# Gated cross-attention with shared and top-two expert feed-forward layers

A Trainium2 kernel in raw Bass, and a series of changes to it. Each change is traced through the code, then its result is given.

The kernel runs gated cross-attention over 16 batches, then a feed-forward part with one shared expert and eight routed experts on 1792 tokens. fp32 operands are split into fp16 high and low parts, so that the tensor engine forms most such products in three passes. The shared expert works on seven tiles of 256 tokens. DVE meanwhile picks two experts per token and computes destination rows, and Pool scatters each row of `xpair` twice into `x_sent`. SP then loads tile after tile back transposed, each expert's tiles run in a runtime loop between values read from `tile_of`, and results are scattered to `y_back`. Engines are ordered by hand-written semaphores, among them `in_w2` and `w2_lo` around the weight buffer `w2s`, and `h_mm`, `h_split`, `y_mm` and `y_made` around the hidden and output tiles.

## The inputs

The reference program's inputs, by name, type and shape:

~~~text
x: float32 [16, 112, 256]
ctx_1024: float32 [16, 375, 256]
fside_BxSxS2_0: float32 [16, 112, 375]
mask_BxSxS2_ik1: int32 [16, 112, 375]
g_xattn: float32 [1]
g_ffn: float32 [1]
L0_xattn_wq_k: float32 [256, 256]
L0_xattn_wq_b: float32 [256]
L0_xattn_wk_k: float32 [256, 256]
L0_xattn_wk_b: float32 [256]
L0_xattn_wv_k: float32 [256, 256]
L0_xattn_wv_b: float32 [256]
L0_xattn_wo_k: float32 [256, 256]
L0_xattn_wo_b: float32 [256]
L0_ffn_norm_weight: float32 [256]
L0_ffn_router_w: float32 [8, 256]
L0_ffn_sw1: float32 [256, 1024]
L0_ffn_sb1: float32 [1024]
L0_ffn_sw2: float32 [1024, 256]
L0_ffn_sb2: float32 [256]
L0_ffn_ew1: float32 [8, 256, 1024]
L0_ffn_eb1: float32 [8, 1024]
L0_ffn_ew2: float32 [8, 1024, 256]
L0_ffn_eb2: float32 [8, 256]
~~~

## The kernel

This version passes the check below. Parts that the changes do not touch are left out, as marked.

~~~python
from contextlib import ExitStack
import concourse.bass as bass
from concourse import mybir
F32, F16, I32 = mybir.dt.float32, mybir.dt.float16, mybir.dt.int32
ALU = mybir.AluOpType
ACT = mybir.ActivationFunctionType
AX = mybir.AxisListType
P = 128
B, S, D = 16, 112, 256
S2, H = 375, 16
DH = D // H
T = B * S
NT = T // P
NTP = 8
KC = 3
KP = S2 // KC
ND = D // P
E, F = 8, 1024
NF = F // P
W2_CUTS = 4
TILE = 256
ST = T // TILE
RT = (2 * T + E * (TILE - 1)) // TILE
ZEROS = B - 4
ZT = -(-(RT + 2) // ZEROS)
ROWS = ZT * ZEROS * TILE
assert ROWS >= (RT + 2) * TILE
WORDS = 4
LINE = 32
RW = -(-(2 * D + WORDS) // LINE) * LINE
YPAD = 4
YROWS = YPAD + 2 * T
SMALLS = 10
PROBS = 8
BIAS_TILES = 2
LEAD = 4
QB = 4
QC = B // QB
Q_TILES = [range(-(-c * QB * S // P), -(-(c + 1) * QB * S // P)) for c in range(QC)]
FIRST, OTHERS = slice(0, Q_TILES[0].stop), slice(Q_TILES[0].stop, NT)
W_ORDER = (1, 0, 2, 3)
HI, LO = 0, 1
PASSES = ((HI, HI), (HI, LO), (LO, HI))
QUAD = 4
ORDER = [h + d for h in range(0, H, 2 * QUAD) for d in (0, 2, 4, 6, 1, 3, 5, 7)]
SLOT = 64
STACK = 3 * DH
PAIR = SLOT + STACK
AT = 2 * QUAD
S2P = KC * P
BACK = 2
LN_EPS, RMS_EPS = 1e-5, 1e-8
BIG = 3.0e38
DOUBLES = NT // 2
PJ_FROM = 11
def flamingo_block(nc, x, ctx, gp, mask, g_xattn, g_ffn, wq, bq, wk, bk, wv, bv, wo, bo, nw, router,
                   sw1, sb1, sw2, sb2, ew1, eb1, ew2, eb2, out):
    x_rows = x.rearrange("b s d -> (b s) d")
    out_rows = out.rearrange("b s d -> (b s) d")
    k_scratch = nc.dram_tensor("k_scratch", (B, H, STACK, S2), F16, kind="Internal").ap()
    q_scratch = nc.dram_tensor("q_scratch", (H, STACK, T), F16, kind="Internal").ap()
    x_sent = nc.dram_tensor("x_sent", (ROWS, RW), F16, kind="Internal").ap()
    y_back = nc.dram_tensor("y_back", (YROWS, D), F32, kind="Internal").ap()
    with ExitStack() as st:
        def sb(name, shape, dt):
            return st.enter_context(nc.sbuf_tensor(name, shape, dt))
        def sem(name):
            return st.enter_context(nc.semaphore(name))
        x_sb = sb("x_sb", [P, NT, D], F32)
        xnT = sb("xnT", [P, 2, ND, T], F16)
        oT = xnT
        x2T = xnT
        qT_all = sb("qT", [P, max(2 * ND * T, NT * RW)], F16)
        qT = qT_all[:, 0:2 * ND * T].rearrange("p (a b t) -> p a b t", a=2, b=ND)
        xpair = qT_all[:, 0:NT * RW].rearrange("p (i c) -> p i c", i=NT)
        xwords = qT_all[:, 0:NT * RW].bitcast(F32).rearrange("p (i c) -> p i c", i=NT)[:, :, D:D + 2]
        arena = sb("arena", [P, H // 2 * T // 2], F32)
        QW = 2 * H * P // 2
        qb_words = arena[:, 0:QW]
        qb = qb_words.bitcast(F16).rearrange("p (a j e t) -> p a j e t", a=2, j=H // 2, e=2)
        probsT = arena[0:KP, QW:QW + AT * KC * S].rearrange("p (n c q) -> p n c q", n=AT, c=KC)
        hid32 = arena[:, 0:NF * TILE].rearrange("p (f n) -> p f n", f=NF)
        hid = arena[:, NF * TILE:2 * NF * TILE].bitcast(F16).rearrange("p (a f n) -> p a f n", a=2, f=NF)
        back = arena[:, 0:NT * 2 * D].rearrange("p (i c d) -> p i c d", i=NT, c=2)
        ARENA, XN2 = H // 2 * T // 2, H // 2 * T // 2 - 9 * D
        assert XN2 >= QW + AT * KC * S and (NT - 9) * D <= QW
        xn2 = [arena[:, at:at + D] for at in ((XN2 + i * D) % ARENA for i in range(NT))]
        kst_all = sb("kst", [P, H * S2], F16)
        kst = kst_all[:, :].rearrange("p (a j k) -> p a j k", a=2, j=H // 2)
        kT = sb("kT", [P, 2, ND, S2], F16)
        ctx_in = sb("ctx_in", [KP, 2, KC, D], F32)
        ctx_pair = sb("ctx_pair", [KP, 2, KC, D], F16)
        ctxT = sb("ctxT", [P, 2, ND, S2P], F16)
        mask_in = sb("mask_in", [S, 2, S2], I32)
        neg = sb("neg", [S, 2, S2], F32)
# ... lines 96 to 99 left out
        XT = 2 * ND * TILE
        xT = probs_all[:, :].bitcast(F16)[:, 0:2 * XT]
        negmax = sb("negmax", [S, 2, H], F32)
        rowsum = sb("rowsum", [S, 2, H], F32)
# ... lines 104 to 106 left out
        o32 = sb("o32", [P, ND, S], F32)
        wpair = sb("wpair", [P, 4, 2, ND, D], F16)
        bcol_in = sb("bcol_in", [4, P], F32)
        bcol = sb("bcol", [P, 4], F32)
        BV_ROWS = (0, 32)
        bv_in = sb("bv_in", [BV_ROWS[1] + 1, D], F32)
        bv_high = sb("bv_high", [BV_ROWS[1] + 1, D], F16)
        bv_rows = sb("bv_rows", [P, D], F16)
        bv_ones = sb("bv_ones", [P, P], F16)
        bo_bc = sb("bo_bc", [P, D], F32)
        nw_bc = sb("nw_bc", [P, D], F32)
        b1 = sb("b1", [P, NF, E + 1], F32)
        sb2_bc = sb("sb2_bc", [P, D], F32)
        b2_bc = kst_all[:, :].bitcast(F32)[:, 0:E * D].rearrange("p (e d) -> p e d", e=E)
        r_in = sb("r_in", [E, D], F32)
        routerT = sb("routerT", [P, 2, ND, E], F16)
        gates = sb("gates", [P, 2], F32)
        ident = sb("ident", [P, P], F32)
        ident16 = sb("ident16", [P, P], F16)
        tri = sb("tri", [P, P], F16)
        ones16 = sb("ones16", [P, P], F16)
        stats = sb("stats", [P, NT, 6], F32)
        mv = sb("mv", [P, NT, 2], F32)
        nrm = sb("nrm", [P, 8, NT], F32)
        rt = sb("rt", [P, 6, NT, E], F32)
        order = sb("order", [P, E], F32)
        before = sb("before", [P, 2, NTP + NT, E], F32)
        top = sb("top", [P, 10, NT], F32)
        count16 = sb("count16", [P, 3, NT, E], F16)
        est = sb("est", [P, 6, E + E], F32)
        est_i = sb("est_i", [P, 2, E], I32)
        tile_of = sb("tile_of", [P, E + 2], I32)
        token_row = sb("token_row", [P, NT], I32)
        words_in = sb("words_in", [P, TILE // P, WORDS], F16)
        words = words_in[:, :, :].bitcast(F32)
        dest = sb("dest", [P, TILE // P], I32)
        slots = sb("slots", [P, 2, NT], I32)
        w1s = sb("w1s", [P, ND, F], F32)
        w2s = sb("w2s", [P, NF, D], F32)
        wstage = w2s[:, :, :].rearrange("p (n c) d -> p n c d", n=4)
        b1_in = w1s[0:E + 1, 0]
        w1 = sb("w1", [P, 2, 2, ND, F], F16)
        w2 = sb("w2", [P, 2, 2, NF, D], F16)
        PAD = 2 * DH
        values_pad = [w[0:KP, 1].rearrange("p a n c -> p (a n c)").bitcast(F32)[:, 0:KC * (H + 1) * PAD].rearrange(
            "p (c n) -> p c n", c=KC) for w in (w1, w2)]
        xn = w1[:, 0].rearrange("p a c f -> p (a c f)").bitcast(F32).rearrange("p (i d) -> p i d", d=D)
        NX = 2 * ND * F // 2 // D
        y_sb = sb("y_sb", [P, TILE // P, D], F32)
        zero = y_sb[:, :, :].rearrange("p a d -> p (a d)").bitcast(F16)
        ps = st.enter_context(nc.psum_tensor("ps", [P, 8, 512], F32))
        SC, PT, OB, PR = (0, 1), (2, 3), (4, 5), (6, 7)
        PJ = (4, 6, 7)
# ... lines 160 to 173 left out
        bo_made, resid = sem("bo_made"), sem("resid")
        neg_made, bias_rows, ctx_pad = sem("neg_made"), sem("bias_rows"), sem("ctx_pad")
        ctx_hi, ctx_lo = sem("ctx_hi"), sem("ctx_lo")
        prep_mm, prep_act, prep_lo = sem("prep_mm"), sem("prep_act"), sem("prep_lo")
# ... lines 178 to 205 left out
        SC_FREE, PROBS_FREE, PT_FREE, AT_FREE, O_FREE, Y_FREE = 2, PROBS, 2, 2, 2, 16 * TILE // P
        def bank(n, rows, cols):
            return ps[0:rows, n, 0:cols]
        POOL_HEADS = (2, 6, 8, 12)
        NPOOL, NDVE = len(POOL_HEADS), H - len(POOL_HEADS)
        def by_pool(n):
            return sum(m <= n for m in POOL_HEADS)
        def by_dve(n):
            return n + 1 - by_pool(n)
        CTX0, CTX1, GP, KEYS0, KEYS1, VALUES2, VALUES01 = range(7)
        def prep_bank(p, use):
            return PR[(p + use) % 2]
        def turned_ctx(k, at):
            return ps[:, at, 0:KC * P].bitcast(F16).rearrange("p (a c n) -> p a c n", a=2, c=KC)
        def turned_sums(at):
            return ps[:, at, 256:256 + ND * S].rearrange("p (c q) -> p c q", c=ND)
        @block.sync
        def _(sp):
            w_of = (wq, wk, wv, wo)
            def load_x(n):
                tiles = slice(Q_TILES[n].start, Q_TILES[n].stop)
                rows = slice(tiles.start * P, tiles.stop * P)
                sp.dma_start(x_sb[:, tiles], x_rows[rows].rearrange("(i p) d -> p i d", p=P)).then_inc(in_x[n], 16)
            def load_attention_weights(n):
                sp.dma_start(wstage[:, n], w_of[n].rearrange("(c p) n -> p c n", p=P)).then_inc(in_w[n], 16)
            def load_context(b, p):
                sp.dma_start(ctx_in[:, p], ctx[bass.ds(b, 1)].rearrange("a (c p) d -> p (a c) d", p=KP)).then_inc(in_ctx[p], 16)
            def load_mask(b, p):
                sp.dma_start(mask_in[:, p], mask[bass.ds(b, 1)].rearrange("a q k -> q (a k)")).then_inc(in_mask[p], 16)
            def load_group_prob(b, p):
                sp.dma_start(gp_in[:, p], gp[bass.ds(b, 1)].rearrange("a q k -> q (a k)")).then_inc(in_gp[p], 16)
            load_x(0)
            load_attention_weights(W_ORDER[0])
# ... lines 239 to 280 left out
            def load_up(e):
                if e > 0:
                    sp.wait_ge(w1_lo, e + 1)
                sp.dma_start(w1s[:, :, :], ew1[e].rearrange("(c p) f -> p c f", p=P)).then_inc(in_w1, 16)
            def load_down(e):
                if e > 0:
                    sp.wait_ge(w2_lo, 1 + W2_CUTS * e)
                sp.dma_start(w2s[:, :, :], ew2[e].rearrange("(c p) d -> p c d", p=P)).then_inc(in_w2, 16)
# ... lines 289 to 296 left out
            def load_queries(b, p):
                for par in range(2):
                    sp.dma_start(qb[par * SLOT:par * SLOT + STACK, p, :, par, 0:S],
                                 q_scratch[:, :, bass.ds(b * S, S)].rearrange("(j e) r t -> e r j t", e=2)[par]).then_inc(q_in[p], 16)
            store_queries(0)
            for m in range(ND):
# ... lines 303 to 309 left out
            def send_zeros(t):
                sp.dma_start(x_sent[bass.ds(t * ZT * TILE, ZT * TILE)].rearrange("(a p) c -> p a c", p=P),
                             zero[:, 0:RW].unsqueeze(1).to_broadcast([P, ZT * TILE // P, RW])).then_inc(z_done, 16)
            def next_context(t, p):
                next_t = sp.compute_val(t + 1)
                sp.wait_ge(in_x[0], 16)
                sp.wait_ge(ctx_lo, next_t)
                load_context(t + 2, p)
            def next_mask(t, p):
                next_t = sp.compute_val(t + 1)
                sp.wait_ge(in_x[0], 16)
                sp.wait_ge(neg_made, next_t)
                load_mask(t + 2, p)
# ... lines 323 to 356 left out
            for c in range(2, QC):
                sp.wait_ge(q_out[c], 64)
            with sp.Fori(QC // 2, B // 2 - 2) as i:
                step(2 * i + 1, 1)
                step(2 * i + 2, 0)
            send_zeros(B - 5)
            step(B - 3, 1, False)
            step(B - 2, 0, False)
            sp.wait_ge(w1_lo, 1)
            sp.wait_ge(w2_lo, 1)
            load_up(0)
            load_down(0)
            sp.wait_ge(av_made, H // QUAD * B + AT_FREE)
            sp.dma_start(b2_bc, eb2.partition_broadcast(P)).then_inc(in_b2, 16)
            load_up(1)
            load_down(1)
            def load_turned(r):
                to = sp.compute_val((r & 1) * XT)
                sp.dma_start_transpose(xT[:, bass.ds(to, XT)].rearrange("p (k n) -> p k n", n=TILE),
                                       x_sent[bass.ds(r * TILE, TILE), 0:2 * D]).then_inc(xT_in, 16)
            def load_words(r):
                sp.dma_start(words_in[:, :, :], x_sent[bass.ds(r * TILE, TILE), 2 * D:2 * D + WORDS].rearrange("(a p) c -> p a c", p=P)).then_inc(words_sent, 16)
            sp.wait_ge(scattered, 16 * 2 * NT)
            load_turned(0)
            load_words(0)
            sp.wait_ge(xT_in, 16)
            load_turned(1)
            sp.wait_ge(tiles_made, 1)
            end = sp.value_load(tile_of[0:1, 0:1], min_val=0, max_val=RT)
            for e in range(E):
                first = end
                if e + 2 < E:
                    load_up(e + 2)
                    load_down(e + 2)
                end = sp.value_load(tile_of[0:1, e + 1:e + 2], min_val=e + 1, max_val=RT)
                with sp.Fori(first, end) as r:
                    used, landed, named = sp.compute_val(NF * r + NF * (ST + 1)), sp.compute_val(16 * r + 32), sp.compute_val(2 * r + 1)
                    sp.wait_ge(in_x[0], 16)
                    sp.wait_ge(h_mm, used)
                    sp.wait_ge(in_x[0], 16)
                    sp.wait_ge(xT_in, landed)
                    load_turned(r + 2)
                    sp.wait_ge(in_x[0], 16)
                    sp.wait_ge(dest_cmp, named)
                    load_words(r + 1)
            turned, sent = sp.compute_val(end * 16 + 32), sp.compute_val(end * 16 + 16)
            sp.wait_ge(in_x[0], 16)
            sp.wait_ge(xT_in, turned)
            sp.wait_ge(in_x[0], 16)
            sp.wait_ge(words_sent, sent)
            done = sp.compute_val(end * Y_FREE + Y_FREE)
            sp.wait_ge(in_x[0], 16)
            sp.wait_ge(y_out, done)
            for n in range(NT // BACK):
                sp.dma_start(back[:, n * BACK:(n + 1) * BACK].rearrange("p i c d -> p i (c d)"),
# ... lines 412 to 419 left out
        def _(pool):
# ... lines 421 to 426 left out
            pool.memset(ones16[:, :], 1.0).then_inc(consts, 1)
            pool.wait_ge(consts, 4)
            for w in (w1, w2):
                pool.memset(w[:, 1].rearrange("p a n c -> p (a n c)").bitcast(F32), 0.0).then_inc(pad_zero, 1)
            pool.wait_ge(pad_zero, 2)
            pool.memset(kst_all[32:64].bitcast(F32), 0.0).then_inc(gap_zero, 1)
            pool.wait_ge(gap_zero, 1)
            pool.memset(qb_words, 0.0).then_inc(gap_zero, 1)
            pool.memset(ctxT[:, :, :, S2:S2P], 0.0).then_inc(ctx_pad, 1)
            pool.memset(qT_all[:, 2 * ND * T:], 0.0).then_inc(ctx_pad, 1)
            pool.memset(bv_rows[:, :], 0.0).then_inc(bias_rows, 1)
            pool.memset(bv_ones[:, :], 0.0).then_inc(bias_rows, 1)
            pool.wait_ge(bias_rows, 2)
            for n, row in enumerate(BV_ROWS):
                pool.memset(bv_ones[row:row + 1], 1.0).then_inc(bias_rows, 1)
                pool.wait_ge(bias_rows, n + 3)
            def make_neg(b, p, n):
                loaded = pool.compute_val(16 * n)
                pool.wait_ge(consts, 4)
                pool.wait_ge(in_mask[p], loaded)
                pool.tensor_scalar(neg[:, p], mask_in[:, p], 1.0e9, -1.0e9, ALU.mult, ALU.add).then_inc(neg_made, 1)
            def context_high(b, p, n, turned, chunks):
                loaded = pool.compute_val(16 * n)
                pool.wait_ge(consts, 4)
                pool.wait_ge(in_ctx[p], loaded)
                if turned is not None:
                    pool.wait_ge(prep_mm, turned)
                pool.tensor_copy(ctx_pair[:, HI, chunks], ctx_in[:, p, chunks]).then_inc(ctx_hi, chunks.stop - chunks.start)
            def context_low(b, p):
                now = pool.compute_val(KC * b + KC)
                pool.wait_ge(consts, 4)
                pool.wait_ge(ctx_hi, now)
                pool.tensor_tensor(ctx_pair[:, LO], ctx_in[:, p], ctx_pair[:, HI], ALU.subtract).then_inc(ctx_lo, 1)
# ... lines 460 to 465 left out
            pool.wait_ge(sent_zero, 1)
            for a in range(TILE // P):
                pool.dma_start(y_back[2 * a:2 * a + 2], y_sb[0:2, 0]).then_inc(y_out, 16)
            pool.memset(tri[:, :], 0.0).then_inc(consts, 1)
# ... lines 470 to 503 left out
            SPLIT_FROM, W_CUTS = B - 5, 4
# ... lines 505 to 555 left out
            for t in range(QC + 1):
                step(t, t % 2, t // 2 + 1, (t + 1) // 2 + 1, first=t == 0)
            with pool.Fori(QC // 2, SPLIT_FROM // 2) as i:
                step(2 * i + 1, 1, i + 1, i + 2)
                step(2 * i + 2, 0, i + 2, i + 2)
# ... lines 561 to 564 left out
            def split_down(n, p):
                pool.wait_ge(in_w2, 16 * n + 16)
                for k in range(W2_CUTS):
                    cut = slice(k * NF // W2_CUTS, (k + 1) * NF // W2_CUTS)
                    pool.tensor_copy(w2[:, p, HI, cut], w2s[:, cut]).then_inc(w2_hi, 1)
                    pool.wait_ge(w2_hi, 2 + W2_CUTS * (n - 1) + k)
                    pool.tensor_tensor(w2[:, p, LO, cut], w2s[:, cut], w2[:, p, HI, cut], ALU.subtract).then_inc(w2_lo, 1)
# ... lines 572 to 578 left out
                pool.tensor_tensor(xn2[i], xn2[i], nw_bc[:, :], ALU.mult).then_inc(n2_made, 1)
            pool.tensor_copy(xwords[:, :, 0], token_row[:, :]).then_inc(word_made, 1)
            pool.wait_ge(word_made, 2)
            pool.wait_ge(n2_hi[0], DOUBLES)
            pool.wait_ge(n2_lo, NT)
            pool.wait_ge(slot_made, 1)
            pool.wait_ge(z_done, 16 * ZEROS)
            for i in range(NT):
                for j in range(2):
                    pool.indirect_dma_start(x_sent[:, :], bass.IndirectOffsetOnAxis(ap=slots[:, j, i:i + 1], axis=0),
                                            xpair[:, i], None).then_inc(scattered, 16)
            pool.wait_ge(h_split, NF // 2 * (ST - 2))
            split_down(1, 1)
            pool.wait_ge(tiles_made, 1)
            for e in range(E):
                first = pool.value_load(tile_of[0:1, e:e + 1], min_val=e, max_val=RT)
                end = pool.value_load(tile_of[0:1, e + 1:e + 2], min_val=e + 1, max_val=RT)
                if e + 1 < E:
                    summed = pool.compute_val(2 * first + 2 * ST)
                    pool.wait_ge(consts, 4)
                    pool.wait_ge(y_mm, summed)
                    split_down(e + 2, e % 2)
                with pool.Fori(first, end) as r:
                    made = pool.compute_val(2 * r + 2 * ST + 4)
                    pool.wait_ge(consts, 4)
                    pool.wait_ge(y_made, made)
                    for a in range(TILE // P):
                        pool.indirect_dma_start(y_back[:, :], bass.IndirectOffsetOnAxis(ap=dest[:, a:a + 1], axis=0),
                                                y_sb[:, a], None).then_inc(y_out, 16)
        @block.scalar
        def _(act):
            def weights_high(n):
                act.wait_ge(in_w[n], 16)
                act.activation(wpair[:, n, HI], wstage[:, n], ACT.Copy, scale=0.25 if n == 0 else 1.0).then_inc(w_hi, 1)
            def turned_high(tiles):
                for i in tiles:
                    act.wait_ge(xn_T, i + 1)
                    act.activation(xnT[:, HI, :, i * P:(i + 1) * P], bank(i % 4, P, D).rearrange("p (c t) -> p c t", c=ND),
                                   ACT.Copy).then_inc(xn_hi, 1)
            def queries_high(c):
                for m in range(ND):
                    act.wait_ge(q_mm, ND * c + m + 1)
                    act.activation(qT[:, HI, m, c * QB * S:(c + 1) * QB * S], bank(OB[m], P, QB * S), ACT.Identity,
                                   bias=bcol[:, m:m + 1]).then_inc(q_hi, 1)
# ... lines 623 to 648 left out
            def head_columns(p, first, end):
                return values_pad[p][:, first:end, 0:H * PAD].rearrange("p c (h e) -> p c h e", h=H)[:, :, :, DH:PAD]
            def take_sums(t, at):
                act.wait_ge(rT_mm, t + 1)
                act.wait_ge(o_read, t + O_FREE)
                act.activation(rT[:, :, :], turned_sums(at), ACT.Copy).then_inc(rT_made, 1)
# ... lines 655 to 685 left out
            act.wait_ge(small_T, 3)
            act.activation(b1[:, :, :], bank(PT[0], P, NF * (E + 1)).rearrange("p (f e) -> p f e", f=NF), ACT.Copy).then_inc(small_out, 1)
            act.activation(routerT[:, HI], bank(PT[1], P, ND * E).rearrange("p (c e) -> p c e", c=ND), ACT.Copy).then_inc(small_out, 1)
            act.activation(gates[:, :], gates[:, :], ACT.Tanh).then_inc(act_gave, 1)
            def copy_probs(t, n):
                act.wait_ge(pt_made, 16 * t + n + 1 + PROBS_FREE)
                act.wait_ge(av_made, H // QUAD * t + n // QUAD - 1 + AT_FREE)
                act.activation(probsT[:, n % AT], bank(PT[n % 2], KP, KC * S).rearrange("p (c q) -> p c q", c=KC), ACT.Copy).then_inc(pt_copied, 1)
            PIECES = {4: KEYS0, 6: KEYS1, 10: VALUES2, 14: VALUES01}
# ... lines 695 to 719 left out
            def center(tiles):
                for i in tiles:
                    act.wait_ge(x2_mean, i + 1)
                    act.activation(xn2[i], x_sb[:, i], ACT.Identity, bias=mv[:, i, 0:1], scale=-1.0).then_inc(n2_centered, 1)
            def normal_high(i):
                act.wait_ge(n2_made, i + 1)
                act.activation(xpair[:, i, 0:D], xn2[i], ACT.Copy, scale=nrm[:, 2, i:i + 1]).then_inc(n2_hi[0], 1)
            def turned(j):
                act.wait_ge(n2_T, 2 * j + 2)
                act.activation(x2T[:, :, :, 2 * j * P:2 * (j + 1) * P].rearrange("p a c t -> p (a c) t"),
                               ps[:, j % 4].bitcast(F16).rearrange("p (c t) -> p c t", t=2 * P), ACT.Copy).then_inc(n2_Ts, 1)
            act.activation(nrm[:, 5, FIRST], nrm[:, 2, FIRST], ACT.Sqrt)
            center(range(2 * (H - PJ_FROM) - 4))
# ... lines 733 to 743 left out
            def split_high(n, p):
                act.wait_ge(in_w1, 16 * n + 16)
                act.activation(w1[:, p, HI], w1s[:, :, :], ACT.Copy).then_inc(w1_hi, 1)
            def activate(i, e):
                for f in range(NF):
                    act.wait_ge(h_mm, NF * i + (f | 1) + 1)
                    act.activation(hid32[:, f], ps[:, f // 2 % 4, f % 2 * TILE:(f % 2 + 1) * TILE], ACT.Relu,
                                   bias=b1[:, f, e:e + 1]).then_inc(h_relu, 1)
                    if f % 2 == 1:
                        two = slice(f - 1, f + 1)
                        act.wait_ge(h_relu, NF * i + f + 1)
                        act.activation(hid[:, HI, two], hid32[:, two], ACT.Copy).then_inc(h_hi, 1)
            activate(0, E)
# ... lines 757 to 772 left out
        def _(pe):
# ... lines 774 to 833 left out
                                  ident[0:S, 0:S])
                if third == KC - 1:
                    mm.then_inc(prep_mm, 1)
            def vals(b, c, part, p, third):
                if part == 0 and third == 0:
                    if c == 2:
                        pe.wait_ge(prep_lo, 2 * b + 1)
                        if isinstance(b, int) and b == 0:
                            pe.wait_ge(w_lo, 5)
                            pe.wait_ge(ctx_pad, 2)
                    elif c == 0:
                        pe.wait_ge(prep_lo, 2 * b + 2)
                to = ps[:, prep_bank(p, VALUES2 if c == 2 else VALUES01), c % 2 * D:c % 2 * D + D]
                if part == 0 and third == 0:
                    pe.matmul(to, bv_ones[:, :], bv_rows[:, :], start=True, stop=False)
                a, w = PASSES[third]
                mm = pe.matmul(to, ctxT[:, a, part, c * KP:c * KP + P], wpair[:, 2, w, part], start=False, stop=(part == 1 and third == 2))
                if part == 1 and third == 2 and c > 0:
                    mm.then_inc(prep_mm, 1)
            def context_whole(b, k, p):
                for third in range(KC):
                    turn_ctx(b, k, p, third)
            def keys_whole(b, p):
                for m in range(ND):
                    for part in range(2):
                        for third in range(KC):
                            keys(b, m, part, p, third)
            def values_whole(b, p):
                for c in (2, 0, 1):
                    for part in range(2):
                        for third in range(KC):
                            vals(b, c, part, p, third)
            def group_prob_whole(t, p, n):
                for third in range(KC):
                    turn_gp(t, p, n, third)
            def turn_sums(t, at):
                pe.wait_ge(rr_made, t + 1 + O_FREE)
                for c in range(ND):
                    mm = pe.transpose(turned_sums(at)[:, c], rrow[:, c * H // ND:(c + 1) * H // ND].rearrange("q h d -> q (h d)"),
                                      ident[0:S, 0:S])
                mm.then_inc(rT_mm, 1)
# ... lines 875 to 1014 left out
            def turn_normal(i):
# ... lines 1016 to 1022 left out
                mm.then_inc(n2_T, 1)
            def hidden(p, rows, columns=range(NF)):
                for f in columns:
                    parts = [(w, a, k) for k in range(ND) for w, a in PASSES]
                    for j, (w, a, k) in enumerate(parts):
                        mm = pe.matmul(ps[:, f // 2 % 4, f % 2 * TILE:(f % 2 + 1) * TILE], w1[:, p, w, k, f * P:(f + 1) * P],
                                       rows(a, k), start=(j == 0), stop=(j == len(parts) - 1))
                    mm.then_inc(h_mm, 1)
            def shared_rows(i):
                return lambda a, k: x2T[:, a, k, bass.ds(i * TILE, TILE)]
            for i in range(NT):
                turn_normal(i)
# ... lines 1035 to 1037 left out
            pe.wait_ge(w1_lo, 1)
            hidden(0, shared_rows(0), range(2))
            route(NT - 2)
            route(NT - 1)
            hidden(0, shared_rows(0), range(2, NF))
            def results(i, p):
                halves = range(TILE // P)
                for f in range(NF):
                    if f % 2 == 0:
                        pe.wait_ge(h_split, (NF // 2) * i + f // 2 + 1)
                    for a in halves:
                        if f == 0:
                            pe.wait_ge(y_made, 2 * i + a + 1)
                        for j, (u, w) in enumerate(PASSES):
                            mm = pe.matmul(ps[:, 4 + a, 0:D], hid[:, u, f, a * P:(a + 1) * P], w2[:, p, w, f],
                                           start=(f == 0 and j == 0), stop=(f == NF - 1 and j == 2))
                        if f == NF - 1:
                            mm.then_inc(y_mm, 1)
            def shared_tile(i):
                hidden(0, shared_rows(i))
                results(i, 0)
            def rank_pairs():
                pe.wait_ge(consts, 6)
                pe.wait_ge(cnt_made, 1)
                rk = bank(PR[1], P, NT * E)
                pe.matmul(rk, tri[:, :], count16[:, 0].rearrange("p i e -> p (i e)"), start=True, stop=False)
                pe.matmul(rk, ones16[:, :], count16[:, 1].rearrange("p i e -> p (i e)"), start=False, stop=True).then_inc(rank_mm, 1)
                pe.matmul(ps[:, PR[1], NT * E:(NT + 1) * E], ones16[:, :], count16[:, 2, 0], start=True, stop=True).then_inc(rank_mm, 1)
            pe.wait_ge(w2_lo, 1)
            results(0, 0)
            hidden(0, shared_rows(1))
            rank_pairs()
            results(1, 0)
            with pe.Fori(2, ST - 1) as i:
                shared_tile(i)
            shared_tile(ST - 1)
            pe.wait_ge(tiles_made, 1)
            for e in range(E):
                first = pe.value_load(tile_of[0:1, e:e + 1], min_val=e, max_val=RT)
                end = pe.value_load(tile_of[0:1, e + 1:e + 2], min_val=e + 1, max_val=RT)
                p = (e + 1) % 2
                pe.wait_ge(w1_lo, e + 2)
                with pe.Fori(first, end) as r:
                    at = [pe.compute_val((r & 1) * XT + j * TILE) for j in range(2 * ND)]
                    turned = pe.compute_val(16 * r + 16)
                    pe.wait_ge(consts, 3)
                    pe.wait_ge(xT_in, turned)
                    hidden(p, lambda a, k: xT[:, bass.ds(at[a * ND + k], TILE)])
                    pe.wait_ge(w2_lo, 1 + W2_CUTS * (e + 1))
                    results(r + ST, p)
        @block.vector
        def _(dve):
            steps = [0]
            def then(ins):
                steps[0] += 1
                ins.then_inc(dve_step, 1)
                dve.wait_ge(dve_step, steps[0])
# ... lines 1095 to 1111 left out
            def weights_low(n):
                dve.wait_ge(w_hi, W_ORDER.index(n) + 1)
                if n == 0:
                    dve.scalar_tensor_tensor(wpair[:, 0, LO], wstage[:, 0], 0.25, wpair[:, 0, HI], ALU.mult, ALU.subtract).then_inc(w_lo, 1)
                else:
                    dve.tensor_tensor(wpair[:, n, LO], wstage[:, n], wpair[:, n, HI], ALU.subtract).then_inc(w_lo, 1)
            def norm_x(tiles):
                for i in tiles:
                    if i >= NX:
                        dve.wait_ge(xn_T, i - NX + 1)
                    dve.tensor_scalar(xn[:, i % NX], x_sb[:, i], mv[:, i, 0:1], nrm[:, 2, i:i + 1], ALU.subtract, ALU.mult).then_inc(xn_made, 1)
            def turned_low(tiles):
                for i in tiles:
                    dve.wait_ge(xn_hi, i + 1)
                    cols = slice(i * P, (i + 1) * P)
                    dve.tensor_tensor(xnT[:, LO, :, cols], bank(i % 4, P, D).rearrange("p (c t) -> p c t", c=ND),
                                      xnT[:, HI, :, cols], ALU.subtract).then_inc(xn_lo, 1)
            def queries_low(c):
                for m in range(ND):
                    dve.wait_ge(q_hi, ND * c + m + 1)
                    cols = slice(c * QB * S, (c + 1) * QB * S)
                    dve.scalar_tensor_tensor(qT[:, LO, m, cols], bank(OB[m], P, QB * S), bcol[:, m:m + 1], qT[:, HI, m, cols],
                                             ALU.add, ALU.subtract).then_inc(q_lo, 1)
            def keys_low(b, m, p):
                dve.wait_ge(prep_act, 7 * b + 1 + KEYS0 + m)
                dve.scalar_tensor_tensor(kT[:, LO, m], bank(prep_bank(p, KEYS0 + m), P, S2), bcol[:, 2 + m:3 + m], kT[:, HI, m],
                                         ALU.add, ALU.subtract).then_inc(prep_lo, 1)
# ... lines 1139 to 1191 left out
            def invert_sums(t, p):
                dve.wait_ge(exp_made, 16 * t + 16)
                if not (isinstance(t, int) and t == 0):
                    dve.wait_ge(rr_made, t + O_FREE)
                dve.reciprocal(rinv[:, :], rowsum[:, p]).then_inc(ri_made, 1)
# ... lines 1197 to 1205 left out
            def tile_stats(i):
                dve.wait_ge(x2_made, i + 1)
                dve.bn_stats(stats[:, i], x_sb[:, i]).then_inc(x2_stats, 1)
            def tile_mean(i):
                dve.wait_ge(x2_stats, i + 1)
                dve.bn_aggr(mv[:, i], stats[:, i]).then_inc(x2_mean, 1)
# ... lines 1212 to 1260 left out
            def normal_high(i):
                dve.wait_ge(n2_made, i + 1)
                dve.tensor_scalar(xpair[:, i, 0:D], xn2[i], nrm[:, 2, i:i + 1], None, ALU.mult).then_inc(n2_hi[1], 1)
            def normal_low(i):
                dve.wait_ge(n2_hi[i % 2], i // 2 + 1)
                dve.scalar_tensor_tensor(xpair[:, i, D:2 * D], xn2[i], nrm[:, 2, i:i + 1], xpair[:, i, 0:D],
                                         ALU.mult, ALU.subtract).then_inc(n2_lo, 1)
# ... lines 1268 to 1273 left out
            def spread(col):
                return col.unsqueeze(2).to_broadcast([P, NT, E])
            def choose(src, n):
                then(dve.tensor_reduce(top[:, n], src, AX.X, ALU.max))
                then(dve.tensor_tensor(rt[:, 3], src, spread(top[:, n]), ALU.is_equal))
                then(dve.tensor_tensor(rt[:, 3], rt[:, 3], order[:, :].unsqueeze(1).to_broadcast([P, NT, E]), ALU.mult))
                then(dve.tensor_reduce(top[:, 2 + n], rt[:, 3], AX.X, ALU.max))
                then(dve.tensor_tensor(rt[:, n], rt[:, 3], spread(top[:, 2 + n]), ALU.is_equal))
            def running(buf, n, pad, steps):
                for k in range(steps):
                    src, to = buf(k % 2), buf((k + 1) % 2)
                    then(dve.tensor_tensor(to[:, pad:pad + n], src[:, pad:pad + n], src[:, pad - 2 ** k:pad - 2 ** k + n], ALU.add))
            def choose_experts():
                dve.wait_ge(rl_mm, NT)
                dve.wait_ge(sum_zero, E + 3)
                choose(logit, 0)
                then(dve.scalar_tensor_tensor(rt[:, 2], rt[:, 0], -BIG, logit, ALU.mult, ALU.add))
                choose(rt[:, 2], 1)
                then(dve.tensor_tensor(before[:, 0, NTP:NTP + NT], rt[:, 0], rt[:, 1], ALU.add))
                then(dve.tensor_copy(count16[:, 0], before[:, 0, NTP:NTP + NT]))
                running(lambda k: before[:, k], NT, NTP, 4)
                then(dve.tensor_copy(count16[:, 1], before[:, 0, NTP - 1:NTP - 1 + NT]))
                dve.tensor_copy(count16[:, 2, 0], before[:, 0, NTP + NT - 1]).then_inc(cnt_made, 1)
                dve.tensor_copy(xwords[:, :, 1], top[:, 2]).then_inc(word_made, 1)
            def place_pairs():
                dve.wait_ge(rank_mm, 2)
                then(dve.tensor_scalar(est_i[:, 0, :], ps[:, PR[1], NT * E:(NT + 1) * E], 1.0, float(TILE - 1), ALU.max, ALU.add))
                then(dve.tensor_scalar(est_i[:, 1, :], est_i[:, 0, :], TILE.bit_length() - 1, None, ALU.arith_shift_right))
                then(dve.tensor_copy(est[:, 0, E:2 * E], est_i[:, 1, :]))
                running(lambda k: est[:, k], E, E, 3)
                dve.tensor_copy(tile_of[:, 0:E + 1], est[:, 1, E - 1:2 * E]).then_inc(tiles_made, 1)
                then(dve.tensor_scalar(est[:, 4, 0:E], est[:, 1, E - 1:2 * E - 1], float(TILE), None, ALU.mult))
                then(dve.tensor_tensor(rt[:, 4], bank(PR[1], P, NT * E).rearrange("p (i e) -> p i e", e=E),
                                       est[:, 4, 0:E].unsqueeze(1).to_broadcast([P, NT, E]), ALU.add))
                then(dve.tensor_tensor(rt[:, 2:4], rt[:, 0:2], rt[:, 4].unsqueeze(1).to_broadcast([P, 2, NT, E]), ALU.mult))
                then(dve.tensor_reduce(top[:, 4:6], rt[:, 2:4], AX.X, ALU.add))
                dve.tensor_copy(slots[:, :, :], top[:, 4:6]).then_inc(slot_made, 1)
                dve.tensor_copy(top[:, 6:8], top[:, 0:2]).then_inc(dve_ask, 1)
            dve.sem_inc(y_made, 2)
            def split_hidden(i):
                for g in range(NF // 2):
                    two = slice(2 * g, 2 * g + 2)
                    dve.wait_ge(h_hi, (NF // 2) * i + g + 1)
                    dve.tensor_tensor(hid[:, LO, two], hid32[:, two], hid[:, HI, two], ALU.subtract).then_inc(h_split, 1)
            def split_up_low(n, p):
                dve.wait_ge(w1_hi, n + 1)
                dve.tensor_tensor(w1[:, p, LO], w1s[:, :, :], w1[:, p, HI], ALU.subtract).then_inc(w1_lo, 1)
            def add_shared(i):
                two = bass.ds(2 * i, 2)
                dve.tensor_tensor(x_sb[:, two], x_sb[:, two], sb2_bc[:, :].unsqueeze(1).to_broadcast([P, 2, D]), ALU.add).then_inc(sb2_added, 1)
                dve.wait_ge(sb2_added, i + 1)
                for a in range(TILE // P):
                    dve.wait_ge(y_mm, 2 * i + a + 1)
                    row = bass.ds(2 * i + a, 1)
                    dve.scalar_tensor_tensor(x_sb[:, row].rearrange("p a d -> p (a d)"), ps[:, 4 + a, 0:D], gates[:, 1:2],
                                             x_sb[:, row].rearrange("p a d -> p (a d)"), ALU.mult, ALU.add).then_inc(y_made, 1)
            def weigh_pairs():
                dve.wait_ge(act_gave, 5)
                then(dve.tensor_scalar(top[:, 6:8], top[:, 6:8], 1.0, None, ALU.add))
                then(dve.reciprocal(top[:, 6:8], top[:, 6:8]))
                then(dve.tensor_tensor(top[:, 8], top[:, 6], top[:, 7], ALU.add))
                then(dve.tensor_scalar(top[:, 8], top[:, 8], 1e-6, None, ALU.add))
                then(dve.reciprocal(top[:, 9], top[:, 8]))
                then(dve.tensor_scalar(top[:, 9], top[:, 9], gates[:, 1:2], None, ALU.mult))
                then(dve.tensor_tensor(top[:, 6:8], top[:, 6:8], top[:, 9].unsqueeze(1).to_broadcast([P, 2, NT]), ALU.mult))
            then(dve.tensor_scalar(sb2_bc[:, :], sb2_bc[:, :], gates[:, 1:2], None, ALU.mult))
            split_hidden(0)
            choose_experts()
            add_shared(0)
            split_hidden(1)
            place_pairs()
            add_shared(1)
            split_up_low(1, 1)
            split_hidden(2)
            add_shared(2)
            weigh_pairs()
            with dve.Fori(3, ST) as i:
                split_hidden(i)
                add_shared(i)
            dve.wait_ge(z_done, 16 * ZEROS)
# ... lines 1354 to 1356 left out
            for e in range(E):
# ... lines 1358 to 1360 left out
                end = dve.value_load(tile_of[0:1, e + 1:e + 2], min_val=e + 1, max_val=RT)
                with dve.Fori(first, end) as r:
                    split_hidden(r + ST)
                    dve.wait_ge(words_sent, 16 * r + 16)
                    dve.wait_ge(y_out, r * Y_FREE + Y_FREE)
                    dve.scalar_tensor_tensor(dest[:, :], words[:, :, 1], float(E - e), words[:, :, 0], ALU.not_equal, ALU.add).then_inc(dest_cmp, 1)
                    dve.wait_ge(dest_cmp, 2 * r + 1)
                    dve.tensor_scalar(dest[:, 1:2], dest[:, 1:2], 2.0, None, ALU.max).then_inc(dest_cmp, 1)
                    for a in range(TILE // P):
                        dve.wait_ge(y_mm, 2 * r + 2 * ST + a + 1)
                        dve.tensor_tensor(y_sb[:, a], ps[:, 4 + a, 0:D], b2_bc[:, e], ALU.add).then_inc(y_made, 1)
            for i in range(NT):
# ... lines 1373 to 1376 left out
_INS = ['x', 'ctx_1024', 'fside_BxSxS2_0', 'mask_BxSxS2_ik1', 'g_xattn', 'g_ffn', 'L0_xattn_wq_k', 'L0_xattn_wq_b',
# ... lines 1378 to 1380 left out
_OUTS = [((B, S, D), 'float32')]
def kernel(**inputs):
    import numpy as _np
    import concourse.bacc as _bacc
    from concourse import mybir as _mybir
# ... lines 1386 to 1388 left out
    for name in _INS:
        a = _np.ascontiguousarray(inputs[name])
        arrays[f"in_{name}_dram"] = a
        args.append(nc.dram_tensor(f"in_{name}_dram", a.shape, _mybir.dt.from_np(a.dtype), kind="ExternalInput").ap())
    for i, (shape, dtype) in enumerate(_OUTS):
        dt = _mybir.dt.from_np(_np.dtype(dtype))
        args.append(nc.dram_tensor(f"out_{i}_dram", shape, dt, kind="ExternalOutput").ap())
# ... lines 1396 to 1400 left out
~~~

## The check

Each version is built for the chip and then run in the instruction-level simulator with its race detector on. The run must end, and the outputs must be finite and agree with the reference within bounds. A version can fail by a data race (a PSUM bank conflict among them), a semaphore race, a deadlock, NaN or inf, wrong values, a read of memory that it has not written, or a refusal by the build. The simulator fills memory that was never written with NaN and refuses most reads of bytes that still belong to an earlier tile.

## Change 1, to the kernel above

~~~diff
--- before.py
+++ after.py
@@ -25,9 +25,7 @@
 ZT = -(-(RT + 2) // ZEROS)
 ROWS = ZT * ZEROS * TILE
 assert ROWS >= (RT + 2) * TILE
-WORDS = 4
-LINE = 32
-RW = -(-(2 * D + WORDS) // LINE) * LINE
+RW = 2 * D + 4
 YPAD = 4
 YROWS = YPAD + 2 * T
 SMALLS = 10
@@ -51,6 +49,7 @@
 BACK = 2
 LN_EPS, RMS_EPS = 1e-5, 1e-8
 BIG = 3.0e38
+BURST = 7
 DOUBLES = NT // 2
 PJ_FROM = 11
 def flamingo_block(nc, x, ctx, gp, mask, g_xattn, g_ffn, wq, bq, wk, bk, wv, bv, wo, bo, nw, router,
@@ -137,7 +136,7 @@
         est_i = sb("est_i", [P, 2, E], I32)
         tile_of = sb("tile_of", [P, E + 2], I32)
         token_row = sb("token_row", [P, NT], I32)
-        words_in = sb("words_in", [P, TILE // P, WORDS], F16)
+        words_in = sb("words_in", [P, TILE // P, RW - 2 * D], F16)
         words = words_in[:, :, :].bitcast(F32)
         dest = sb("dest", [P, TILE // P], I32)
         slots = sb("slots", [P, 2, NT], I32)
@@ -375,19 +374,19 @@
                 sp.dma_start_transpose(xT[:, bass.ds(to, XT)].rearrange("p (k n) -> p k n", n=TILE),
                                        x_sent[bass.ds(r * TILE, TILE), 0:2 * D]).then_inc(xT_in, 16)
             def load_words(r):
-                sp.dma_start(words_in[:, :, :], x_sent[bass.ds(r * TILE, TILE), 2 * D:2 * D + WORDS].rearrange("(a p) c -> p a c", p=P)).then_inc(words_sent, 16)
+                sp.dma_start(words_in[:, :, :], x_sent[bass.ds(r * TILE, TILE), 2 * D:RW].rearrange("(a p) c -> p a c", p=P)).then_inc(words_sent, 16)
             sp.wait_ge(scattered, 16 * 2 * NT)
             load_turned(0)
             load_words(0)
             sp.wait_ge(xT_in, 16)
             load_turned(1)
+            load_down(1)
             sp.wait_ge(tiles_made, 1)
             end = sp.value_load(tile_of[0:1, 0:1], min_val=0, max_val=RT)
             for e in range(E):
                 first = end
                 if e + 2 < E:
                     load_up(e + 2)
-                    load_down(e + 2)
                 end = sp.value_load(tile_of[0:1, e + 1:e + 2], min_val=e + 1, max_val=RT)
                 with sp.Fori(first, end) as r:
                     used, landed, named = sp.compute_val(NF * r + NF * (ST + 1)), sp.compute_val(16 * r + 32), sp.compute_val(2 * r + 1)
@@ -399,6 +398,8 @@
                     sp.wait_ge(in_x[0], 16)
                     sp.wait_ge(dest_cmp, named)
                     load_words(r + 1)
+                if e + 2 < E:
+                    load_down(e + 2)
             turned, sent = sp.compute_val(end * 16 + 32), sp.compute_val(end * 16 + 16)
             sp.wait_ge(in_x[0], 16)
             sp.wait_ge(xT_in, turned)
@@ -433,7 +434,6 @@
             pool.wait_ge(gap_zero, 1)
             pool.memset(qb_words, 0.0).then_inc(gap_zero, 1)
             pool.memset(ctxT[:, :, :, S2:S2P], 0.0).then_inc(ctx_pad, 1)
-            pool.memset(qT_all[:, 2 * ND * T:], 0.0).then_inc(ctx_pad, 1)
             pool.memset(bv_rows[:, :], 0.0).then_inc(bias_rows, 1)
             pool.memset(bv_ones[:, :], 0.0).then_inc(bias_rows, 1)
             pool.wait_ge(bias_rows, 2)
@@ -585,6 +585,9 @@
             pool.wait_ge(z_done, 16 * ZEROS)
             for i in range(NT):
                 for j in range(2):
+                    n = 2 * i + j
+                    if n % BURST == 0 and n > 0:
+                        pool.wait_ge(h_split, NF // 2 * (n // BURST + 2))
                     pool.indirect_dma_start(x_sent[:, :], bass.IndirectOffsetOnAxis(ap=slots[:, j, i:i + 1], axis=0),
                                             xpair[:, i], None).then_inc(scattered, 16)
             pool.wait_ge(h_split, NF // 2 * (ST - 2))
@@ -840,7 +843,7 @@
                         pe.wait_ge(prep_lo, 2 * b + 1)
                         if isinstance(b, int) and b == 0:
                             pe.wait_ge(w_lo, 5)
-                            pe.wait_ge(ctx_pad, 2)
+                            pe.wait_ge(ctx_pad, 1)
                     elif c == 0:
                         pe.wait_ge(prep_lo, 2 * b + 2)
                 to = ps[:, prep_bank(p, VALUES2 if c == 2 else VALUES01), c % 2 * D:c % 2 * D + D]
@@ -1065,10 +1068,8 @@
                 pe.matmul(ps[:, PR[1], NT * E:(NT + 1) * E], ones16[:, :], count16[:, 2, 0], start=True, stop=True).then_inc(rank_mm, 1)
             pe.wait_ge(w2_lo, 1)
             results(0, 0)
-            hidden(0, shared_rows(1))
             rank_pairs()
-            results(1, 0)
-            with pe.Fori(2, ST - 1) as i:
+            with pe.Fori(1, ST - 1) as i:
                 shared_tile(i)
             shared_tile(ST - 1)
             pe.wait_ge(tiles_made, 1)
@@ -1283,12 +1284,14 @@
                 for k in range(steps):
                     src, to = buf(k % 2), buf((k + 1) % 2)
                     then(dve.tensor_tensor(to[:, pad:pad + n], src[:, pad:pad + n], src[:, pad - 2 ** k:pad - 2 ** k + n], ALU.add))
-            def choose_experts():
+            def choose_first():
                 dve.wait_ge(rl_mm, NT)
                 dve.wait_ge(sum_zero, E + 3)
                 choose(logit, 0)
                 then(dve.scalar_tensor_tensor(rt[:, 2], rt[:, 0], -BIG, logit, ALU.mult, ALU.add))
+            def choose_second():
                 choose(rt[:, 2], 1)
+            def count_pairs():
                 then(dve.tensor_tensor(before[:, 0, NTP:NTP + NT], rt[:, 0], rt[:, 1], ALU.add))
                 then(dve.tensor_copy(count16[:, 0], before[:, 0, NTP:NTP + NT]))
                 running(lambda k: before[:, k], NT, NTP, 4)
@@ -1310,8 +1313,8 @@
                 dve.tensor_copy(slots[:, :, :], top[:, 4:6]).then_inc(slot_made, 1)
                 dve.tensor_copy(top[:, 6:8], top[:, 0:2]).then_inc(dve_ask, 1)
             dve.sem_inc(y_made, 2)
-            def split_hidden(i):
-                for g in range(NF // 2):
+            def split_hidden(i, pairs=range(NF // 2)):
+                for g in pairs:
                     two = slice(2 * g, 2 * g + 2)
                     dve.wait_ge(h_hi, (NF // 2) * i + g + 1)
                     dve.tensor_tensor(hid[:, LO, two], hid32[:, two], hid[:, HI, two], ALU.subtract).then_inc(h_split, 1)
@@ -1337,11 +1340,16 @@
                 then(dve.tensor_scalar(top[:, 9], top[:, 9], gates[:, 1:2], None, ALU.mult))
                 then(dve.tensor_tensor(top[:, 6:8], top[:, 6:8], top[:, 9].unsqueeze(1).to_broadcast([P, 2, NT]), ALU.mult))
             then(dve.tensor_scalar(sb2_bc[:, :], sb2_bc[:, :], gates[:, 1:2], None, ALU.mult))
-            split_hidden(0)
-            choose_experts()
+            split_hidden(0, range(1))
+            choose_first()
+            split_hidden(0, range(1, 2))
+            choose_second()
+            split_hidden(0, range(2, 3))
+            count_pairs()
+            split_hidden(0, range(3, NF // 2))
             add_shared(0)
+            place_pairs()
             split_hidden(1)
-            place_pairs()
             add_shared(1)
             split_up_low(1, 1)
             split_hidden(2)
~~~

The change sets RW to 2 * D + 4, drops the qT_all tail memset, adds load_down(1) after load_turned(1), moves load_down(e + 2) behind each loop, paces the scatters, and reorders router and shared-tile work. Two things are to be checked: whether each in_w2 threshold in split_down admits the intended, stable w2s contents, and whether the cnt_made, rank_mm and h_split waits can all be met.

`load_down(e)` waits `sp.wait_ge(w2_lo, 1 + W2_CUTS * e)` and adds 16 to in_w2; `split_down(n, p)` reads w2s once in_w2 reaches `16 * n + 16`. These thresholds fit one load per expert: `load_down(0)` for 32, `load_down(1)` for 48, `load_down(2)` for 64. The added `load_down(1)` leaves the call after `load_up(1)` in place, so it now stands twice. The wait inside each is for w2_lo 5, which `split_down(1, 1)` makes. The first brings in_w2 to 48, the second to 64.

Pool's `split_down(2, 0)` passes at 48 and copies w2s into w2. No wait holds it until 64, and no wait holds the second load behind it, so that DMA can write w2s during the copy. `split_down(3, 1)` holds a second fault: the duplicate meets its 64 without `load_down(2)`. It stands later on Pool's queue.

The cnt_made, rank_mm and h_split waits are sound. `count_pairs` makes cnt_made before tile 0's last split, rank_mm follows `results(0, 0)`, and h_split 12, 16 and 20 need none of the scatters. The unordered write and read of w2s remain a data race.

Verdict: it fails with a data race.

Result: the version failed with a data race.

~~~text
RaceCondition: Single-core race (core 0)
READ(w2s) without proper synchronization with prior op WRITE(w2s) that updates in_w2 to 64, but this READ only waited on in_w2 >= 48. The prior op is SDMA packets on HWDGE queue of SP (qSPDynamicHW) engines 0,1,2,3,4,5,6,7,8,9,10,11,12,13,14,15 (#266 on engine 0).
Prior Instruction I-629 :  SP DMACopy wait:S[w2_lo]>=5 out=[dt.float32@w2s_set:[[2048, 128], [256, 8], [1, 256]]] in=[dt.float32@in_L0_ffn_ew2_dram_set+262144:[[256, 128], [32768, 8], [1, 256]]] queue=qSPDynamicHW mode=Copy oob_is_err=True cce_op=AluOpType.bypass single_packet=False ant_dge_precooked=True  update:S[in_w2]+=16
Current Instruction I-1957 :  PL TensorCopy wait:S[in_w2]>=48 out=[dt.float16@w2_set:[[8192, 128], [1, 512]]] in=[dt.float32@w2s_set:[[2048, 128], [1, 512]]]  update:S[w2_hi]++1
~~~

## Change 2, to the kernel above

~~~diff
--- before.py
+++ after.py
@@ -25,9 +25,7 @@
 ZT = -(-(RT + 2) // ZEROS)
 ROWS = ZT * ZEROS * TILE
 assert ROWS >= (RT + 2) * TILE
-WORDS = 4
-LINE = 32
-RW = -(-(2 * D + WORDS) // LINE) * LINE
+RW = 2 * D + 4
 YPAD = 4
 YROWS = YPAD + 2 * T
 SMALLS = 10
@@ -137,7 +135,7 @@
         est_i = sb("est_i", [P, 2, E], I32)
         tile_of = sb("tile_of", [P, E + 2], I32)
         token_row = sb("token_row", [P, NT], I32)
-        words_in = sb("words_in", [P, TILE // P, WORDS], F16)
+        words_in = sb("words_in", [P, TILE // P, RW - 2 * D], F16)
         words = words_in[:, :, :].bitcast(F32)
         dest = sb("dest", [P, TILE // P], I32)
         slots = sb("slots", [P, 2, NT], I32)
@@ -375,7 +373,7 @@
                 sp.dma_start_transpose(xT[:, bass.ds(to, XT)].rearrange("p (k n) -> p k n", n=TILE),
                                        x_sent[bass.ds(r * TILE, TILE), 0:2 * D]).then_inc(xT_in, 16)
             def load_words(r):
-                sp.dma_start(words_in[:, :, :], x_sent[bass.ds(r * TILE, TILE), 2 * D:2 * D + WORDS].rearrange("(a p) c -> p a c", p=P)).then_inc(words_sent, 16)
+                sp.dma_start(words_in[:, :, :], x_sent[bass.ds(r * TILE, TILE), 2 * D:RW].rearrange("(a p) c -> p a c", p=P)).then_inc(words_sent, 16)
             sp.wait_ge(scattered, 16 * 2 * NT)
             load_turned(0)
             load_words(0)
@@ -433,7 +431,6 @@
             pool.wait_ge(gap_zero, 1)
             pool.memset(qb_words, 0.0).then_inc(gap_zero, 1)
             pool.memset(ctxT[:, :, :, S2:S2P], 0.0).then_inc(ctx_pad, 1)
-            pool.memset(qT_all[:, 2 * ND * T:], 0.0).then_inc(ctx_pad, 1)
             pool.memset(bv_rows[:, :], 0.0).then_inc(bias_rows, 1)
             pool.memset(bv_ones[:, :], 0.0).then_inc(bias_rows, 1)
             pool.wait_ge(bias_rows, 2)
@@ -840,7 +837,7 @@
                         pe.wait_ge(prep_lo, 2 * b + 1)
                         if isinstance(b, int) and b == 0:
                             pe.wait_ge(w_lo, 5)
-                            pe.wait_ge(ctx_pad, 2)
+                            pe.wait_ge(ctx_pad, 1)
                     elif c == 0:
                         pe.wait_ge(prep_lo, 2 * b + 2)
                 to = ps[:, prep_bank(p, VALUES2 if c == 2 else VALUES01), c % 2 * D:c % 2 * D + D]
~~~

The change shortens RW to 2 * D + 4, sizes words_in and load_words by it, removes the memset of the qT_all tail, and lowers the ctx_pad wait to 1. Two things are to be checked: whether every column of xpair that the scatters read has been written, and whether ctx_pad reaching 1 still orders the ctxT padding memset before the matmuls in vals.

`normal_high` writes `xpair[:, i, 0:D]`, `normal_low` writes `xpair[:, i, D:2 * D]`, and the two xwords copies fill fp32 columns 256 and 257, which are fp16 columns 512 to 515. RW is now 516, so a row has no other column. The buffer has 14 * 516 = 7224 columns against 7168 for qT. The last 56 are columns 460 to 515 of row 13, which `normal_low(13)` and the words write. Before the scatters Pool waits for `n2_lo` 14, `n2_hi[0]` 7 and `word_made` 2, and each `normal_low` has itself waited for its `n2_hi`. Every byte read has been written, without the memset. words_in keeps 516 - 512 = 4 fp16 columns, hence two fp32 words.

The ctxT memset is the printed increment of ctx_pad that remains. A Pool instruction completes when all eight cores are done and their writes have landed, as the Trainium skill's GPSIMD Engine Reference states, so a count of 1 means the padding is in place. In `vals` only `c == 2` reads it, at columns 250 to 377 against padding from 375, and the wait stands in that branch.

Verdict: it passes the check.

Result: the version passed the check.

## Change 3, on top of change 2

~~~diff
--- before.py
+++ after.py
@@ -49,6 +49,7 @@
 BACK = 2
 LN_EPS, RMS_EPS = 1e-5, 1e-8
 BIG = 3.0e38
+BURST = 7
 DOUBLES = NT // 2
 PJ_FROM = 11
 def flamingo_block(nc, x, ctx, gp, mask, g_xattn, g_ffn, wq, bq, wk, bk, wv, bv, wo, bo, nw, router,
@@ -367,7 +368,6 @@
             sp.wait_ge(av_made, H // QUAD * B + AT_FREE)
             sp.dma_start(b2_bc, eb2.partition_broadcast(P)).then_inc(in_b2, 16)
             load_up(1)
-            load_down(1)
             def load_turned(r):
                 to = sp.compute_val((r & 1) * XT)
                 sp.dma_start_transpose(xT[:, bass.ds(to, XT)].rearrange("p (k n) -> p k n", n=TILE),
@@ -379,13 +379,13 @@
             load_words(0)
             sp.wait_ge(xT_in, 16)
             load_turned(1)
+            load_down(1)
             sp.wait_ge(tiles_made, 1)
             end = sp.value_load(tile_of[0:1, 0:1], min_val=0, max_val=RT)
             for e in range(E):
                 first = end
                 if e + 2 < E:
                     load_up(e + 2)
-                    load_down(e + 2)
                 end = sp.value_load(tile_of[0:1, e + 1:e + 2], min_val=e + 1, max_val=RT)
                 with sp.Fori(first, end) as r:
                     used, landed, named = sp.compute_val(NF * r + NF * (ST + 1)), sp.compute_val(16 * r + 32), sp.compute_val(2 * r + 1)
@@ -397,6 +397,8 @@
                     sp.wait_ge(in_x[0], 16)
                     sp.wait_ge(dest_cmp, named)
                     load_words(r + 1)
+                if e + 2 < E:
+                    load_down(e + 2)
             turned, sent = sp.compute_val(end * 16 + 32), sp.compute_val(end * 16 + 16)
             sp.wait_ge(in_x[0], 16)
             sp.wait_ge(xT_in, turned)
@@ -582,6 +584,9 @@
             pool.wait_ge(z_done, 16 * ZEROS)
             for i in range(NT):
                 for j in range(2):
+                    n = 2 * i + j
+                    if n % BURST == 0 and n > 0:
+                        pool.wait_ge(h_split, NF // 2 * (n // BURST + 2))
                     pool.indirect_dma_start(x_sent[:, :], bass.IndirectOffsetOnAxis(ap=slots[:, j, i:i + 1], axis=0),
                                             xpair[:, i], None).then_inc(scattered, 16)
             pool.wait_ge(h_split, NF // 2 * (ST - 2))
@@ -1280,12 +1285,14 @@
                 for k in range(steps):
                     src, to = buf(k % 2), buf((k + 1) % 2)
                     then(dve.tensor_tensor(to[:, pad:pad + n], src[:, pad:pad + n], src[:, pad - 2 ** k:pad - 2 ** k + n], ALU.add))
-            def choose_experts():
+            def choose_first():
                 dve.wait_ge(rl_mm, NT)
                 dve.wait_ge(sum_zero, E + 3)
                 choose(logit, 0)
                 then(dve.scalar_tensor_tensor(rt[:, 2], rt[:, 0], -BIG, logit, ALU.mult, ALU.add))
+            def choose_second():
                 choose(rt[:, 2], 1)
+            def count_pairs():
                 then(dve.tensor_tensor(before[:, 0, NTP:NTP + NT], rt[:, 0], rt[:, 1], ALU.add))
                 then(dve.tensor_copy(count16[:, 0], before[:, 0, NTP:NTP + NT]))
                 running(lambda k: before[:, k], NT, NTP, 4)
@@ -1307,8 +1314,8 @@
                 dve.tensor_copy(slots[:, :, :], top[:, 4:6]).then_inc(slot_made, 1)
                 dve.tensor_copy(top[:, 6:8], top[:, 0:2]).then_inc(dve_ask, 1)
             dve.sem_inc(y_made, 2)
-            def split_hidden(i):
-                for g in range(NF // 2):
+            def split_hidden(i, pairs=range(NF // 2)):
+                for g in pairs:
                     two = slice(2 * g, 2 * g + 2)
                     dve.wait_ge(h_hi, (NF // 2) * i + g + 1)
                     dve.tensor_tensor(hid[:, LO, two], hid32[:, two], hid[:, HI, two], ALU.subtract).then_inc(h_split, 1)
@@ -1334,11 +1341,16 @@
                 then(dve.tensor_scalar(top[:, 9], top[:, 9], gates[:, 1:2], None, ALU.mult))
                 then(dve.tensor_tensor(top[:, 6:8], top[:, 6:8], top[:, 9].unsqueeze(1).to_broadcast([P, 2, NT]), ALU.mult))
             then(dve.tensor_scalar(sb2_bc[:, :], sb2_bc[:, :], gates[:, 1:2], None, ALU.mult))
-            split_hidden(0)
-            choose_experts()
+            split_hidden(0, range(1))
+            choose_first()
+            split_hidden(0, range(1, 2))
+            choose_second()
+            split_hidden(0, range(2, 3))
+            count_pairs()
+            split_hidden(0, range(3, NF // 2))
             add_shared(0)
+            place_pairs()
             split_hidden(1)
-            place_pairs()
             add_shared(1)
             split_up_low(1, 1)
             split_hidden(2)
~~~

The change moves load_down(1) after load_turned(1) and load_down(e + 2) behind each expert loop, paces the scatters on h_split, and interleaves the router's steps with split_hidden. Two things are to be checked: whether the in_w2 and w2_lo waits still give split_down the right w2s contents without a cycle, and whether the h_split counts awaited between scatters are reached without needing those scatters.

`split_down(n, p)` waits for in_w2 `16 * n + 16` and raises w2_lo to 1 + 4n; `load_down(e)` waits for w2_lo 1 + 4e and raises in_w2 to 16e + 32. `load_down(1)` still stands once, so each threshold names one load, and each load follows the last read of the contents before it. At expert e Pool's `split_down(e + 2, e % 2)` needs `load_down(e + 1)`, which SP now issues after its loop for expert e - 1 (for e = 0, after `load_turned(1)`). That loop waits on h_mm and dest_cmp of tiles up to expert e - 1, and on xT_in of transposes that SP itself has already issued. The results of those tiles need w2_lo 1 + 4e at most, made by `split_down(e)` from `load_down(e - 1)`. Through y_out, dest_cmp also needs Pool's scatters to y_back for expert e - 1; these stand behind `split_down(e + 1, (e - 1) % 2)`, which needs `load_down(e)`, and SP issues that before the loop. Each need points to an earlier load, so no cycle forms.

The scatters pause at n = 7, 14 and 21 for h_split 12, 16 and 20, the splits of shared tiles 0 to 4. Those need PE, ACT and DVE, and `split_up_low(1, 1)` needs `load_up(0)`, which SP issues before `sp.wait_ge(scattered, 16 * 2 * NT)`. `place_pairs`, now before `split_hidden(1)`, needs rank_mm 2; PE reaches `rank_pairs` after `hidden(0, shared_rows(1))`, which waits for no tile 1 split.

Verdict: it passes the check.

Result: the version passed the check.

## Change 4, on top of change 2

~~~diff
--- before.py
+++ after.py
@@ -1062,10 +1062,8 @@
                 pe.matmul(ps[:, PR[1], NT * E:(NT + 1) * E], ones16[:, :], count16[:, 2, 0], start=True, stop=True).then_inc(rank_mm, 1)
             pe.wait_ge(w2_lo, 1)
             results(0, 0)
-            hidden(0, shared_rows(1))
             rank_pairs()
-            results(1, 0)
-            with pe.Fori(2, ST - 1) as i:
+            with pe.Fori(1, ST - 1) as i:
                 shared_tile(i)
             shared_tile(ST - 1)
             pe.wait_ge(tiles_made, 1)
~~~

The change moves rank_pairs ahead of tile 1's matmuls and takes tile 1 into the loop, which now starts at 1. Two things are to be checked: whether the waits between rank_pairs, choose_experts, split_hidden(1) and place_pairs can all be met in the new order, and whether the h_mm, h_split and y_made counts for tile 1 are the same inside the loop.

DVE's order is `split_hidden(0)`, `choose_experts()`, `add_shared(0)`, `split_hidden(1)`, `place_pairs()`. PE's is now `results(0, 0)`, `rank_pairs()`, then tile 1. `results(0, 0)` needs h_split 1 to 4 from `split_hidden(0)` and y_made 1 and 2 from `dve.sem_inc(y_made, 2)`. `rank_pairs` needs cnt_made from `choose_experts`, which needs rl_mm 14 from the `route` calls issued earlier on PE. Nothing there waits for tile 1. `add_shared(0)` takes y_mm 1 and 2, `split_hidden(1)` takes h_hi 5 to 8 after tile 1's `hidden`, and `place_pairs` finds rank_mm already at 2. Each wait is met by something issued earlier.

Tile 1 in the loop has i = 1: `hidden` raises h_mm from 8 to 16, `results` waits for h_split 5 to 8 and for y_made 3 and 4. `add_shared(0)` has brought y_made to 4 ahead of `split_hidden(1)`. The rows start at column 256 of x2T in both forms. The loop runs tiles 1 to 5 and `shared_tile(ST - 1)` runs tile 6, so with tile 0 all seven run once. Bank 7 holds the rank sums, while tile 1 uses banks 0 to 5.

Verdict: it passes the check.

Result: the version passed the check.

## Change 5, on top of change 2

~~~diff
--- before.py
+++ after.py
@@ -25,7 +25,9 @@
 ZT = -(-(RT + 2) // ZEROS)
 ROWS = ZT * ZEROS * TILE
 assert ROWS >= (RT + 2) * TILE
-RW = 2 * D + 4
+WORDS = 4
+LINE = 32
+RW = -(-(2 * D + WORDS) // LINE) * LINE
 YPAD = 4
 YROWS = YPAD + 2 * T
 SMALLS = 10
~~~

The change rounds RW up to a multiple of LINE again, leaving words_in and load_words sized by RW and the qT_all tail without a memset. Two things are to be checked: whether every column of xpair up to RW is written before the scatters read it, and whether words still yields the two intended values at indices 0 and 1 from the wider words_in.

RW is 544 again: 516 rounded up to a multiple of 32. The xpair writers are `normal_high` on columns 0 to 255, `normal_low` on 256 to 511 and the two xwords copies on 512 to 515. Columns 516 to 543 of each row have no writer through xpair. For rows 0 to 12 they lie below column 13 * 544 = 7072, inside the 7168 columns that the queries filled as qT. Row 13 spans 7072 to 7615, so its columns 516 to 543 are 7588 to 7615, beyond qT. The version it starts from has no memset of that tail. The scatter of `xpair[:, i]` at i = 13 reads all 544 columns, 28 of them never written.

The second place is sound: words_in has 32 fp16 columns per row, or 16 fp32 words, and indices 0 and 1 are still fp16 columns 512 to 515. `load_turned` takes only `0:2 * D` and DVE only words 0 and 1, so stale padding would not harm a chip's result. The simulator, however, refuses this read of unwritten qT bytes.

Verdict: it reads memory that it has not written, or goes out of bounds.

Result: the version read memory that it had not written, or went out of bounds.

~~~text
RuntimeError: Attempt to read data for sbuf tensor qT (id: 8) accessed memory that's partially uninitialized
~~~

## Change 6, on top of change 2

~~~diff
--- before.py
+++ after.py
@@ -837,7 +837,7 @@
                         pe.wait_ge(prep_lo, 2 * b + 1)
                         if isinstance(b, int) and b == 0:
                             pe.wait_ge(w_lo, 5)
-                            pe.wait_ge(ctx_pad, 1)
+                            pe.wait_ge(ctx_pad, 2)
                     elif c == 0:
                         pe.wait_ge(prep_lo, 2 * b + 2)
                 to = ps[:, prep_bank(p, VALUES2 if c == 2 else VALUES01), c % 2 * D:c % 2 * D + D]
~~~

The change raises the wait in vals for the first batch from ctx_pad 1 to ctx_pad 2. Two things are to be checked: whether the instructions that increment ctx_pad bring it to 2, and whether everything those increments depend on can complete before the first matmul in vals is issued.

In the version it starts from, the printed code adds to ctx_pad in one place: `pool.memset(ctxT[:, :, :, S2:S2P], 0.0).then_inc(ctx_pad, 1)`. The line is straight code outside any loop, so it runs once and ctx_pad ends at 1. The memset of the qT_all tail, whose increment would have been the second, is not in that version. The new wait asks for 2.

On what the increment depends: the memset stands behind Pool's waits for pad_zero 2 and gap_zero 1, which Pool's own memsets make, and no wait on the values stands there. It completes, and then no increment is left to come.

PE meets the wait for batch 0 in `vals` with c = 2, part 0, third 0, ahead of the bias matmul. Matmuls start in program order, so none behind it runs. The group's closing `mm.then_inc(prep_mm, 1)` is never issued, the engine that should take VALUES2 out of PSUM waits for that prep_mm count, and the prep_act counts after it stay unmade. With PE stopped, scores and probabilities stop too: the kernel deadlocks.

Verdict: it deadlocks.

Result: the version deadlocked.

~~~text
DeadlockException: Deadlock detected!
simulate(): machine quiescent with 53 timeline(s) still parked — deadlock:
  core 0 I-124: parked on SemWait { wait: SyncWait { sync_type: semaphore, id: 147, ant_name: Some("prep_act"), wait_mode: sem_ge_imm, wait_value: Some(11), wait_reg: None }, receive_overhead_ns: 0 }
  core 0 I-1261: parked on SemWait { wait: SyncWait { sync_type: semaphore, id: 157, ant_name: Some("exp_made"), wait_mode: sem_ge_imm, wait_value: Some(3), wait_reg: None }, receive_overhead_ns: 35 }
  core 0 I-1264: parked on DeviceAcquire { device: Engine { engine: Pool, component: WAIT_STAGE }, role: OTHER, parts: DeviceParts { mask: 65535, mode: 0 } }
[cut]
~~~

## Change 7, to the kernel above

~~~diff
--- before.py
+++ after.py
@@ -840,7 +840,7 @@
                         pe.wait_ge(prep_lo, 2 * b + 1)
                         if isinstance(b, int) and b == 0:
                             pe.wait_ge(w_lo, 5)
-                            pe.wait_ge(ctx_pad, 2)
+                            pe.wait_ge(ctx_pad, 1)
                     elif c == 0:
                         pe.wait_ge(prep_lo, 2 * b + 2)
                 to = ps[:, prep_bank(p, VALUES2 if c == 2 else VALUES01), c % 2 * D:c % 2 * D + D]
~~~

The change lowers the wait in vals for the first batch from ctx_pad 2 to ctx_pad 1, leaving both memsets that increment ctx_pad in place. Two things are to be checked: whether ctx_pad at 1 guarantees that the ctxT padding has been written, and whether the memset of the qT_all tail stays ordered before every later access to those bytes through xpair and xwords.

Pool issues the ctxT memset and then the memset of `qT_all[:, 2 * ND * T:]`, each adding 1 to ctx_pad. The Trainium skill's GPSIMD Engine Reference says that a core starts the next instruction only after its share of the current one, and that an instruction completes when all eight cores are done. The ctxT memset thus completes first, and a count of 1 means its padding is written. The matmuls behind the wait read ctxT, wpair and the bias rows, none of which lies in qT_all.

The tail is columns 7168 to 7615, in row 13 of xpair, whose start is 13 * 544 = 7072; qT ends at 7167. After the memset Pool queues two bias memsets and waits at `pool.wait_ge(bias_rows, 2)`. Those finish after the tail memset on every core, so passing this wait means the tail is written. Pool's later `n2_made` increments follow that point. Both `normal_high` versions wait on n2_made, `normal_low` waits on n2_hi, Pool's word copy stands behind the same wait, and DVE's word copy needs router logits of the normalised rows. The scatters to x_sent come later on Pool and find the 28 padding columns of row 13 zeroed.

Verdict: it passes the check.

Result: the version passed the check.
